# A change to a kernel

A Trainium2 kernel in raw Bass. Each change is traced through the code before it is run; then its result is given, and at the end why.

## The inputs

The reference program's inputs, by name, type and shape:

~~~text
x: float32 [1, 256, 512]
ctx_512: float32 [1, 4096, 128]
L0_xattn_Wq: float32 [2048, 512]
L0_xattn_w_kc_q: float32 [16, 128, 384]
L0_xattn_w_kc_kv: float32 [16, 128, 128]
L0_xattn_W_qr: float32 [16, 384, 64]
L0_xattn_W_kr: float32 [16, 128, 64]
L0_xattn_Wo: float32 [512, 2048]
L0_attn_ln_w: float32 [512]
L0_attn_ln_b: float32 [512]
L0_attn_W_in: float32 [512, 1536]
L0_attn_W_out: float32 [512, 512]
L0_ffn_w1: float32 [1408, 512]
L0_ffn_w2: float32 [512, 1408]
L0_ffn_w3: float32 [1408, 512]
~~~

## The kernel

This version passes the check below. Parts that the changes do not touch are left out, as marked.

~~~python
import concourse.bass as bass
from concourse import mybir
from contextlib import ExitStack
TOK = 256
TT = TOK // 128
DM = 512
DK = DM // 128
KEYS = 4096
DC = 128
XH = 16
HK = 128
DCQ = 384
QC = DCQ // 128
RR = 64
AH = 16
DH = DM // AH
# ... lines 17 to 23 left out
def program(nc, x_in, ctxT, kcos, ksin, qcos, qsin, wq, wkcq, wqr, wkr, wkv, wo,
            ln_w, ln_b, w_q, w_k, w_v, w_out, acos, asin, w1, w2, w3, out):
    f32, f32r, bf16, f16 = mybir.dt.float32, mybir.dt.float32r, mybir.dt.bfloat16, mybir.dt.float16
    ALU, ACT, AX = mybir.AluOpType, mybir.ActivationFunctionType, mybir.AxisListType
    KB = 1024
    EXLAG, LOLAG, AVLAG, CXLAG = 8, 16, 24, 32
    TURN, LAST = 48, 6
    KSCALE, QSCALE, PSCALE = 2.0 ** 15, 2.0 ** 15, 2.0 ** 15
    TINY = 1e-30
    NCH = KEYS // 512
    SPLIT_STEPS = (12, 14, 16, 17, 18, 19, 20, 21, 22, 23)
    PRODUCT_STEPS = (18, 19, 20, 21, 22, 23)
    EARLY = NCH
    STEPS = XH + 6
    QKV_BANK = ((4, 2, 3), (5, 6, 3))
# ... lines 39 to 41 left out
    with ctx:
        A = 16512
        B = A + 64 * KB
        C = B + 32 * KB
        D = C + 32 * KB
        EF = D + 32 * KB
        G = EF + 28 * KB
        def at(name, offset, shape, dt=f32):
            return nc.alloc_sbuf_tensor_at(name, shape, dt, offset=offset)
        WQG = 4
        wkcq_sb = at("wkcq_sb", A, [128, 2, WQG, DCQ])
# ... lines 53 to 68 stand in the diff
        KH = at("KH", B + 16 * KB, [128, KEYS], f16)
        KL = at("KL", B + 24 * KB, [128, KEYS], f16)
        split = at("split", C, [128, 4, 16, 2, 128], f16)
        QF = at("QF", D, [128, XH, TOK])
        pT16 = at("pT16", EF, [128, 4, 8, 2, 128], f16)
        wkv_sb = at("wkv_sb", EF + 16 * KB, [128, XH, HK])
# ... lines 75 to 78 left out
        wo_sb = [at(f"wo_sb{k}", o, [128, XH // 2, DM]) for k, o in enumerate((B, D + 16 * KB))]
        wo_lo = [at(f"wo_lo{k}", o, [128, XH // 2, DM], f32r) for k, o in enumerate((B, D + 16 * KB))]
        wo_hi = at("wo_hi", A, [128, XH, DM], f32r)
        winq_sb = at("winq_sb", C, [128, DK, DM])
        wink_sb = at("wink_sb", C + 8 * KB, [128, DK, DM])
        winv_sb = at("winv_sb", EF, [128, DK, DM])
        wout_sb = at("wout_sb", D, [128, FG, DM])
        h1 = at("h1", A + 54 * KB, [128, TT, DM])
        z1 = at("z1", A + 58 * KB, [128, TT, DM])
# ... lines 88 to 107 left out
        def small(name, shape, dt=f32):
            size = 4 if dt == f32 or dt == f32r else 2
            for n in shape[1:]:
                size *= n
            t = at(name, off[0], shape, dt)
            off[0] += (size + 31) // 32 * 32
            return t
# ... lines 115 to 118 left out
        qcur = at("qcur", shared, [128, 3, 2, TOK], f16)
# ... lines 120 to 127 left out
        qcos_sb = at("qcos_sb", tables, [128, QC * TOK])
        qsin_sb = at("qsin_sb", tables + 3 * KB, [128, QC * TOK])
# ... lines 130 to 137 left out
        nt = small("nt", [128, TT])
        mx = small("mx", [128, 3, 4])
        negm = small("negm", [128, 3])
# ... lines 141 to 149 stand in the diff
        qpart, qtotal, qunscale, qrec, qfac = [at(name, EF + 24 * KB + 64 * k, [128, XH]) for k, name in enumerate(
            ("qpart", "qtotal", "qunscale", "qrec", "qfac"))]
        qback = small("qback", [128, 3])
# ... lines 153 to 170 left out
        ps = ctx.enter_context(nc.psum_tensor("ps", [128, 8 * 512], f32))
        def bank(n, a=0, b=512):
            return ps[:, n * 512 + a:n * 512 + b]
        def sem(name):
            return ctx.enter_context(nc.semaphore(name))
# ... lines 176 to 193 left out
        dve_chain = sem("dve_chain")
# ... lines 195 to 211 left out
        kh_done = sem("kh_done")
        kl_done = sem("kl_done")
        kmul_done = sem("kmul_done")
        kr_done = sem("kr_done")
# ... lines 216 to 222 stand in the diff
        qtotal_done = sem("qtotal_done")
        qtotal_ps = sem("qtotal_ps")
# ... lines 225 to 234 stand in the diff
        qf_done = sem("qf_done")
        qhk_copied = sem("qhk_copied")
        qhk_done = sem("qhk_done")
# ... lines 238 to 240 left out
        qr_copied = sem("qr_copied")
        qr_done = sem("qr_done")
        qrope_done = sem("qrope_done")
# ... lines 244 to 259 left out
        wclip_done = sem("wclip_done")
        win_in = sem("win_in")
        wkv_in = sem("wkv_in")
# ... lines 263 to 269 stand in the diff
        wo_lo_done = sem("wo_lo_done")
        wout_in = sem("wout_in")
        wround_done = sem("wround_done")
# ... lines 273 to 284 left out
        ctx_in = [sem(f"ctx_in{k}") for k in range(2)]
        wo_in = [sem(f"wo_in{k}") for k in range(4)]
# ... lines 287 to 289 left out
        wqr_in = [sem(f"wqr_in{k}") for k in range(2)]
        wq_in = [sem(f"wq_in{k}") for k in range(XH // WQG)]
        def wait(eng, sem, value):
            if not isinstance(value, int) or value > 0:
                eng.wait_ge(sem, value)
        def attention_loop(eng, step, start, end):
# ... lines 296 to 299 left out
            with eng.Fori(2, LAST) as i:
                for s in range(TURN):
# ... lines 302 to 304 left out
        def global_step(i, s):
            return TURN * (i - 1) + 16 + s
# ... lines 307 to 313 left out
            return w[:, 2 * q // WQG % 2, :, first:first + 2 * HK]
        def score_bank(s):
            r, c = s // 8, s % 8 // 2
# ... lines 317 to 322 stand in the diff
            return w[h // (XH // 2)][:, h % (XH // 2), :]
        def k_rows(copy, t, a):
            part = slice(a * DH, (a + 1) * DH)
            return copy(kbd[part, a::HPG, t * 128:(t + 1) * 128], bank(t)[part, :].rearrange("p (g k) -> p g k", g=FG))
        block = ctx.enter_context(nc.Block())
        @block.sync
        def _(sp):
            def load_wq(g):
                if g >= 2:
                    sp.wait_ge(qhk_done, 2 * (g - 1))
# ... lines 333 to 336 left out
                sp.dma_start(wkcq_sb[:, g % 2], wkcq[:, g * WQG:(g + 1) * WQG, :]).then_inc(wkcq_in[g], 16)
            def load_ctx(n):
                if n >= 2:
# ... lines 340 to 371 stand in the diff
            load_wq(3)
            load_ctx(3)
            load_wkcq(3)
            for n in range(4, NCH):
                load_ctx(n)
            sp.wait_ge(qr_done, XH)
            sp.wait_ge(kl_done, NCH)
            for k in range(4):
                key = slice(k * 1024, (k + 1) * 1024)
# ... lines 381 to 391 stand in the diff
            sp.dma_start(acs[:, :, 1], asin).then_inc(lnp_in, 16)
            def turn_row(r):
                for c in range(4):
# ... lines 395 to 397 left out
                    part = split[:, split_slot(r, c // 2), c % 2 * 8:c % 2 * 8 + 8]
                    sp.dma_start_transpose(pT16[:, c].rearrange("p b x q -> p (b x) q"),
# ... lines 400 to 405 stand in the diff
            sp.dma_start(winv_sb[:, :, :], w_v).then_inc(win_in, 16)
            sp.dma_start(w1_sb[:, :], w1).then_inc(w1_in, 16)
# ... lines 408 to 416 left out
        def _(pool):
# ... lines 418 to 420 left out
            for m in (ident, identb):
                nc.gpsimd.affine_select(out=m[:, :], in_=m[:, :], compare_op=ALU.not_equal, fill=1.0, base=0,
# ... lines 423 to 434 stand in the diff
                    query_sum(p - 2)
# ... lines 436 to 444 stand in the diff
                if p != 3:
                    query_sum(p - 2)
            def head_queries(h):
                k = (h + 2) % 3
                pool.wait_ge(qfac_done, 1 if h < 2 else 2)
                wait(pool, scores_done, 8 * (h - 2))
                nc.gpsimd.tensor_scalar(qscaled[:, :], QF[:, h, :], qfac[:, h:h + 1], None, ALU.mult).then_inc(qscaled_done, 1)
                nc.gpsimd.tensor_copy(qback[:, k:k + 1], qunscale[:, h:h + 1]).then_inc(qcur_done, 1)
                pool.wait_ge(qscaled_done, h)
                nc.gpsimd.tensor_copy(qcur[:, k, 0], qscaled[:, :]).then_inc(qcur_done, 1)
                pool.wait_ge(qcur_done, 3 * h - 1)
                nc.gpsimd.tensor_tensor(qcur[:, k, 1], qscaled[:, :], qcur[:, k, 0], ALU.subtract).then_inc(qcur_done, 1)
                pool.wait_ge(qcur_done, 3 * h)
            def context_row(row):
                pool.wait_ge(acc_copied, row + 1)
                nc.gpsimd.tensor_tensor(ctx_rows[:, row, :], acc[:, row % 2, 0], acc[:, row % 2, 1], ALU.add)\
                    .then_inc(ctxc_done, 1)
            pool.wait_ge(qhk_done, XH // 2)
# ... lines 463 to 496 left out
        def _(pe):
            def transposes(dst, src, n, idn=ident):
                for c in range(n):
                    last = nc.tensor.transpose(dst[:, c * 128:(c + 1) * 128], src[:, c * 128:(c + 1) * 128], idn[:, :])
                return last
            def token_transposes(src, first, count):
                for t in range(TT):
                    for c in range(DK):
                        o = ps[:, first * 512 + c * TOK + t * 128:first * 512 + c * TOK + t * 128 + 128]
                        last = nc.tensor.transpose(o, src[:, t, c * 128:(c + 1) * 128], ident[:, :])
                last.then_inc(count, 1)
# ... lines 508 to 510 left out
                                     start=True, stop=True)
            pe.wait_ge(const_done, 4)
# ... lines 513 to 519 stand in the diff
                for a in range(2):
                    last = nc.tensor.matmul(bank(n % 2, a * TOK, (a + 1) * TOK), wkv_sb[:, 2 * n + a, :],
                                            ctx_c[:, 2 * n + a, :], start=True, stop=True)
                last.then_inc(ctxl_ps, 1)
            def output_product(t, h):
# ... lines 525 to 527 left out
                tok = slice(t * 128, (t + 1) * 128)
                nc.tensor.matmul(bank(2 + t), ctxl_hi[:, h, tok], wo_hi[:, h, :], start=(h == 0), stop=False)
                nc.tensor.matmul(bank(2 + t), ctxl_hi[:, h, tok], wo_part(wo_lo, h), start=False, stop=False)
                last = nc.tensor.matmul(bank(2 + t), ctxl_lo[:, h, tok], wo_hi[:, h, :], start=False, stop=(h == XH - 1))
                if h == XH - 1:
                    last.then_inc(xo_done, 1)
            def attention_step(i, s):
                if active(i, s, 0):
# ... lines 536 to 538 left out
                    if j == 0 and r % 2 == 0:
                        if first_row:
                            pe.wait_ge(qcur_first, 3)
                        else:
                            pe.wait_ge(qcur_done, 3 * (3 * i + r // 2 - 2))
                    if first_row:
                        pe.wait_ge(kh_done, j + 1)
                        pe.wait_ge(kl_done, j + 1)
                        if j == 0:
                            pe.wait_ge(qhk_copied, XH // 2)
                            pe.wait_ge(qfac_done, 1)
# ... lines 550 to 553 left out
                    if j % 2 == 0:
                        wait(pe, row_copied, 4 * row + j // 2 - 2)
                    o = bank(score_bank(s) + j % 2)
                    q = [qcur[:, r // 2, x, r % 2 * 128:r % 2 * 128 + 128] for x in range(2)]
                    key = slice(j * 512, (j + 1) * 512)
                    nc.tensor.matmul(o, q[0], KH[:, key], start=True, stop=False)
                    nc.tensor.matmul(o, q[0], KL[:, key], start=False, stop=False)
                    last = nc.tensor.matmul(o, q[1], KH[:, key], start=False, stop=True)
                    if j % 2 == 1:
                        last.then_inc(scores_done, 1)
                if active(i, s, AVLAG):
                    row, r = row_of(i, s, AVLAG)
                    b = (s - AVLAG) % 8
# ... lines 567 to 573 stand in the diff
                        pe.wait_ge(pt_in[b // 2], 16 * row + 16)
                    for k in range(4):
# ... lines 576 to 578 left out
                        last = nc.tensor.matmul(bank(6 + r % 2, 0, 128), VL[:, 4 * b + k, :], p[:, 0, :],
                                                start=False, stop=(b == 7 and k == 3))
                    last.then_inc(av_done, 1)
# ... lines 582 to 584 left out
                    output_product(0, PRODUCT_STEPS.index(s))
            def query_total(k):
# ... lines 587 to 593 stand in the diff
            token_transposes(z0, 0, zT_done)
            for p in range(STEPS):
                if p % 2 == 0 and p < XH:
                    q = p // 2
                    wait(pe, qhk_copied, q)
# ... lines 599 to 601 left out
                    for a in range(2):
                        head = slice(a * HK, (a + 1) * HK)
                        for c in range(DK):
# ... lines 605 to 610 left out
                            last = nc.tensor.matmul(o, lo, hT_hi[:, c, :], start=False, stop=(c == DK - 1))
                    last.then_inc(qhk_done, 1)
                h = p - 2
                if 0 <= h < XH:
# ... lines 615 to 617 left out
                    wait(pe, qrot_done, 5 * (h - 1))
                    for c in range(QC):
                        o = (2 + h % 2 * 2) * 512 + c * TOK
# ... lines 621 to 659 stand in the diff
                    if t == 0 and h == XH // 2:
                        value_product(XH // 2 - 1)
# ... lines 662 to 667 left out
            def project(t, j, chunks=range(DK)):
                w = (wink_sb, winq_sb, winv_sb)[j]
                pe.wait_ge(win_in, 48)
                for c in chunks:
                    if j == 0:
                        pe.wait_ge(hTn_done, t * DK + c + 1)
                    last = nc.tensor.matmul(bank(QKV_BANK[t][j]), hTn[:, c, t * 128:(t + 1) * 128], w[:, c, :],
                                            start=(c == 0), stop=(c == DK - 1))
                if c == DK - 1:
                    last.then_inc(qkv_done, 1)
# ... lines 678 to 697 left out
            def head_scores(u):
# ... lines 699 to 706 left out
                for a in range(2):
                    if u == 0:
                        pe.wait_ge(kbd_done[a], 2 * TT)
                    last = nc.tensor.matmul(bank(4 + u % 2 * 2 + a), qT[:, t, g, :],
# ... lines 711 to 770 left out
            def hidden_transposes(t):
                for k, (a, b) in enumerate(HPARTS):
                    pe.wait_ge(hb_done, 2 * t + k + 1)
                    wait(pe, hT_done, 2 * (t - 1) + k + 1)
                    for c in range(a // 128, b // 128):
                        o = bank(6 + k).bitcast(bf16)[:, c * 128 - a:(c + 1) * 128 - a]
                        last = nc.tensor.transpose(o, hb[:, t, c * 128:(c + 1) * 128], identb[:, :])
# ... lines 778 to 780 left out
            for t in range(TT):
                pe.wait_ge(h2T_done, t + 1)
                for j, w in enumerate((w1b, w3b)):
# ... lines 784 to 787 left out
                    for n in range(3):
                        a, b = n * 512, min((n + 1) * 512, FF)
                        for c in range(DK):
                            last = nc.tensor.matmul(bank(3 * j + n, 0, b - a), h2T[:, t, c * 128:(c + 1) * 128],
# ... lines 792 to 800 left out
            for t in range(TT):
# ... lines 802 to 807 left out
                for k, (a, b) in enumerate(HPARTS):
                    pe.wait_ge(hT_done, 2 * t + k + 1)
                    for c in range(a // 128, b // 128):
                        last = nc.tensor.matmul(bank(t), hT[:, t, c * 128:(c + 1) * 128], w2b[:, c * DM:(c + 1) * DM],
                                                start=(c == 0), stop=(c == FC - 1))
                last.then_inc(down_done, 1)
        @block.scalar
        def _(act):
# ... lines 816 to 821 left out
            def query_weight_high(q):
                act.wait_ge(wq_in[2 * q // WQG], 16)
                wait(act, qhk_done, q - 1)
                nc.scalar.activation(wq_hi[q % 2][:, :, :], wq_pair(wq_sb, q), ACT.Copy).then_inc(wq_hi_done, 1)
# ... lines 826 to 828 left out
            for b in range(2):
                nc.scalar.activation(hT_hi[:, 2 * b:2 * b + 2, :].rearrange("p c t -> p (c t)"), bank(b), ACT.Copy)\
                    .then_inc(hT_hi_done, 1)
            for p in range(STEPS):
                if p % 2 == 1 and p + 3 < XH:
                    query_weight_high((p + 3) // 2)
                if p % 2 == 0 and p < XH:
# ... lines 836 to 874 stand in the diff
            def accumulator_copy(row, par):
                act.wait_ge(av_done, 8 * row + 8)
                wait(act, ctxc_done, row - 1)
                nc.scalar.activation(acc[:, par].rearrange("p x q -> p (x q)"), bank(6 + par, 0, 256), ACT.Identity,
                                     scale=unscale[:, 0:1]).then_inc(acc_copied, 1)
            def attention_step(i, s):
                if s % 8 in (0, 1) and active(i, s, EXLAG):
                    row, r = row_of(i, s, EXLAG)
                    k, half = r % 3, s % 8
                    if half == 0:
                        act.wait_ge(negm_done, row + 1)
                    part = rows[:, k, half * 2048:(half + 1) * 2048]
                    nc.scalar.activation(part, part, ACT.Exp, bias=negm[:, k:k + 1],
                                         accum_out=zpart[:, k, half:half + 1]).then_inc(exp_done, 1)
                if s % 8 == 2 and active(i, s, CXLAG):
                    row, r = row_of(i, s, CXLAG)
                    accumulator_copy(row, r % 2)
                if s % 8 in (3, 4) and active(i, s, EXLAG):
                    row, r = row_of(i, s, EXLAG)
                    k, half = r % 3, s % 8 - 3
                    if half == 0:
                        act.wait_ge(rz_done, row + 1)
                    if isinstance(i, int) and row == 0:
                        act.wait_ge(qr_done, XH)
                    for c in range(2 * half, 2 * half + 2):
                        wait(act, pt_in[c], 16 * (row - 1))
                    nc.scalar.activation(split[:, split_slot(r, half), :, 0, :], rows[:, k, half * 2048:(half + 1) * 2048].rearrange(
                        "p (b k) -> p b k", k=128), ACT.Identity, scale=rz[:, k:k + 1]).then_inc(hi_done, 1)
                if last_turn(i) and s % 2 == 1 and 3 <= s < XH + 1:
                    context_high(s // 2 - 1)
                if last_turn(i) and s in SPLIT_STEPS:
                    output_weight_high(SPLIT_STEPS.index(s))
# ... lines 907 to 918 left out
            def abs_sum(j, c):
# ... lines 920 to 924 left out
                nc.scalar.activation(junk[:, 0:n], wf[:, c * n:(c + 1) * n], ACT.Abs,
                                     accum_out=wpart[:, j, c:c + 1]).then_inc(junk_done, 1)
# ... lines 927 to 1003 left out
        def _(dve):
            chain = [0]
            def link(ins):
                chain[0] += 1
                ins.then_inc(dve_chain, 1)
                dve.wait_ge(dve_chain, chain[0])
            roots, variances = [0], [0]
            def layernorm(src, dst, first=0, end=TT, in_psum=None, copied=None):
                tiles = slice(first, end)
                for t in range(first, end):
                    nc.vector.bn_stats(st[:, t, :], src[:, t, :] if in_psum is None else in_psum).then_inc(dve_chain, 1)
                chain[0] += end - first
                dve.wait_ge(dve_chain, chain[0])
# ... lines 1017 to 1021 left out
                nc.vector.tensor_scalar(ve[:, tiles], mv[:, tiles, 1], EPS, None, ALU.add).then_inc(dve_chain, 1)
                chain[0] += 1
                dve.wait_ge(dve_chain, chain[0])
                dve.wait_ge(sd_done, roots[0])
                link(nc.vector.reciprocal(rs[:, tiles], sd[:, tiles]))
                for t in range(first, end):
                    nc.vector.scalar_tensor_tensor(out=nt[:, t:t + 1], in0=rs[:, t:t + 1], scalar=ve[:, t:t + 1],
                                                   in1=rs[:, t:t + 1], op0=ALU.mult, op1=ALU.mult).then_inc(dve_chain, 1)
                chain[0] += end - first
                dve.wait_ge(dve_chain, chain[0])
                link(nc.vector.tensor_scalar(nt[:, tiles], nt[:, tiles], -0.5, 1.5, ALU.mult, ALU.add))
                link(nc.vector.tensor_tensor(rs[:, tiles], rs[:, tiles], nt[:, tiles], ALU.mult))
                for t in range(first, end):
                    if copied is not None:
# ... lines 1036 to 1043 stand in the diff
                dve.wait_ge(wq_hi_done, q + 1)
                nc.vector.tensor_tensor(wq_pair(wq_lo, q), wq_pair(wq_sb, q), wq_hi[q % 2][:, :, :].bitcast(f32),
                                        ALU.subtract).then_inc(wq_lo_done, 1)
            query_weight_low(0)
            for b in range(2):
                dve.wait_ge(hT_hi_done, b + 1)
                chunks = slice(2 * b, 2 * b + 2)
                nc.vector.tensor_tensor(hT_lo[:, chunks, :].rearrange("p c t -> p (c t)"), bank(b),
                                        hT_hi[:, chunks, :].rearrange("p c t -> p (c t)").bitcast(f32),
                                        ALU.subtract).then_inc(hT_lo_done, 1)
            def context_low(n):
                dve.wait_ge(ctxl_hi_done, n + 1)
                pair = slice(2 * n, 2 * n + 2)
                nc.vector.tensor_tensor(ctxl_lo[:, pair, :].rearrange("p h t -> p (h t)"), bank(n % 2),
                                        ctxl_hi[:, pair, :].rearrange("p h t -> p (h t)").bitcast(f32),
                                        ALU.subtract).then_inc(ctxl_lo_done, 1)
            def output_weight_low(h):
                dve.wait_ge(wo_hi_done, h + 1)
                nc.vector.tensor_tensor(wo_part(wo_lo, h), wo_part(wo_sb, h), wo_hi[:, h, :].bitcast(f32),
                                        ALU.subtract).then_inc(wo_lo_done, 1)
            def row_scale(row, k):
                dve.wait_ge(exp_done, 2 * row + 2)
                nc.vector.tensor_scalar(zsum[:, k:k + 1], zpart[:, k, 0:1], zpart[:, k, 1:2], 1.0 / PSCALE, ALU.add, ALU.mult)\
                    .then_inc(zsum_done, 1)
# ... lines 1068 to 1087 stand in the diff
                dve.wait_ge(qtotal_ps, k + 1)
                link(nc.vector.tensor_scalar(qunscale[:, a:b], bank((1, 7)[k], 0, b - a), TINY, 1.0 / QSCALE, ALU.max, ALU.mult))
                link(nc.vector.reciprocal(qrec[:, a:b], qunscale[:, a:b]))
                nc.vector.tensor_scalar(qfac[:, a:b], qrec[:, a:b], kinv[:, 0:1], None, ALU.mult).then_inc(qfac_done, 1)
            def attention_step(i, s):
                if s % 8 in (0, 2) and active(i, s, LOLAG):
                    row, r = row_of(i, s, LOLAG)
                    k, half = r % 3, s % 8 // 2
                    dve.wait_ge(hi_done, 2 * row + half + 1)
                    nc.vector.scalar_tensor_tensor(out=split[:, split_slot(r, half), :, 1, :],
                                                   in0=rows[:, k, half * 2048:(half + 1) * 2048].rearrange("p (b k) -> p b k", k=128),
                                                   scalar=rz[:, k:k + 1], in1=split[:, split_slot(r, half), :, 0, :],
                                                   op0=ALU.mult, op1=ALU.subtract).then_inc(lo_done, 1)
                if s % 2 == 1 and active(i, s, 0):
                    row, r = row_of(i, s, 0)
                    k, c = r % 3, s % 8 // 2
                    n = 4 * row + c
                    dve.wait_ge(scores_done, n + 1)
                    if isinstance(i, int) and i < 2:
                        if s == 33:
                            dve.wait_ge(qhk_done, XH // 2)
                        if s == 41:
                            dve.wait_ge(kh_done, NCH)
                            dve.wait_ge(kl_done, NCH)
                        if s == 1:
                            dve.wait_ge(qbig_done, XH)
                    nc.vector.tensor_scalar(rows[:, k, c * 1024:(c + 1) * 1024],
                                            ps[:, score_bank(s) * 512:(score_bank(s) + 2) * 512], qback[:, r // 2:r // 2 + 1], None,
                                            ALU.mult, ALU.max, accum_out=mx[:, k, c:c + 1]).then_inc(row_copied, 1)
                    if c == 3:
                        dve.wait_ge(row_copied, n + 1)
                        nc.vector.tensor_reduce(negm[:, k:k + 1], mx[:, k, :], AX.X, ALU.max, negate=True)\
                            .then_inc(negm_done, 1)
                if s % 8 == 3 and active(i, s, EXLAG):
                    row, r = row_of(i, s, EXLAG)
                    row_scale(row, r % 3)
                if last_turn(i) and s % 2 == 1 and 3 <= s < XH + 1:
                    context_low(s // 2 - 1)
                if last_turn(i) and s in SPLIT_STEPS:
                    output_weight_low(SPLIT_STEPS.index(s))
            for p in range(STEPS):
                if p % 2 == 0 and p + 2 < XH:
                    query_weight_low(p // 2 + 1)
                h = p - 2
                if 0 <= h < XH:
# ... lines 1133 to 1141 stand in the diff
                                                qsin_sb[:, a * TOK:(a + 1) * TOK], ALU.mult).then_inc(qrot_done, 1)
                    for a, b in ((0, 64), (64, 0)):
                        nc.vector.tensor_tensor(qrot[a:a + 64, h % 2, 2 * TOK:], ps[b:b + 64, o + 2 * TOK:o + 3 * TOK],
                                                qsin_sb[b:b + 64, 2 * TOK:], ALU.mult).then_inc(qrot_done, 1)
                if p % 2 == 0 and 0 <= (p - 4) // 2 < NCH:
                    n = (p - 4) // 2
# ... lines 1148 to 1175 stand in the diff
            for h in range(len(SPLIT_STEPS), XH):
                if h == 13:
                    context_low(XH // 2 - 1)
                output_weight_low(h)
            for t in range(TT):
                dve.wait_ge(xo_done, t + 1)
                nc.vector.tensor_tensor(x_sb[:, t, :], bank(2 + t), x_sb[:, t, :], ALU.add).then_inc(x1_done, 1)
# ... lines 1183 to 1186 left out
            def rotate(t, j):
                dve.wait_ge(qkn_done, 2 * t + j + 1)
                wait(dve, rot_done, 2 * t + j)
# ... lines 1190 to 1193 left out
                nc.vector.tensor_tensor(a, src, cos, ALU.mult).then_inc(dve_chain, 1)
                for e in range(2):
                    sin = acs[:, t, 1, e::2].unsqueeze(1).broadcast_to([128, AH, ROT // 2])
                    nc.vector.tensor_tensor(b[:, :, e::2], src[:, :, 1 - e::2], sin, ALU.mult).then_inc(dve_chain, 1)
                chain[0] += 3
                dve.wait_ge(dve_chain, chain[0])
                nc.vector.tensor_tensor(src, a, b, ALU.add).then_inc(rot_done, 1)
# ... lines 1201 to 1383 left out
~~~

## The check

Each version is built for the chip and then run in the instruction-level simulator with its race detector on. The run must end, and the outputs must be finite and agree with the reference within bounds. A version can fail by a data race, a semaphore race, a deadlock, NaN or inf, wrong values, a read of memory that it has not written, or a refusal by the build. The simulator fills memory that was never written with NaN and refuses most reads of bytes that still belong to an earlier tile. The race detector takes semaphore waits and drains, with what follows from them, as order. Queue order serves between TensorE's matmuls and transposes, except in the row-tile case below; on another engine it does not order a compute instruction's write after an earlier compute instruction's read, whatever the distance. It also counts as data races, when nothing orders them, two engines on one PSUM bank and 32-partition quadrant, reads included; two matmuls from different row tiles of one tiling mode into one bank and quadrant; and two Pool instructions in which different Q7 cores both read or both write the same 16 partitions, the cores being counted from each operand's start partition. A wait on an engine's compute instruction covers its earlier compute instructions. Most reads of SBUF or PSUM bytes last written under another tensor's name are refused, padding included.

## Change 1, to the kernel above

~~~diff
--- before.py
+++ after.py
@@ -53,16 +53,17 @@
         wq_sb = at("wq_sb", A + 16 * KB, [128, 2, DK, WQG * HK])
         wq_lo = at("wq_lo", A + 16 * KB, [128, 2, DK, WQG * HK], f32r)
         stage = at("stage", A + 36 * KB, [128, 2, 3, 512])
-        qrope = at("qrope", A + 48 * KB, [128, 2, QC * TOK])
-        qrot = at("qrot", A + 54 * KB, [128, 2, QC * TOK])
+        qrot = at("qrot", A + 48 * KB, [128, 2, QC * TOK])
         hT_lo = at("hT_lo", A + 60 * KB, [128, DK, TOK], f32r)
         qhk = at("qhk", B, [128, XH, TOK])
-        wqr_sb = at("wqr_sb", C, [128, 2, XH // 2 * QC, 2 * RR])
+        wqr_sb = at("wqr_sb", C, [128, 2, XH // 2 * QC, RR])
+        qrope = at("qrope", C + 12 * KB, [128, 4, QC * TOK])
         wq_hi = [at(f"wq_hi{k}", C + (24 + 4 * k) * KB, [128, DK, 2 * HK], f32r) for k in range(2)]
         keys = at("keys", D + 16 * KB, [128, KEYS])
         qrT = at("qrT", EF, [128, 2, TOK])
-        absolute = at("absolute", EF + 4 * KB, [128, KEYS // 2], bf16)
-        wkr_sb = at("wkr_sb", EF + 16 * KB, [128, XH, DC])
+        absolute = at("absolute", EF + 4 * KB, [128, 512], bf16)
+        qabsolute = at("qabsolute", EF + 6 * KB, [128, TOK], bf16)
+        wkr_sb = at("wkr_sb", EF + 16 * KB, [128, XH // 2, DC])
         rows = at("rows", A, [128, 3, KEYS])
         VH = at("VH", A + 48 * KB, [128, KEYS // 128, 128], f16)
         VL = at("VL", A + 56 * KB, [128, KEYS // 128, 128], f16)
@@ -141,9 +142,8 @@
         zpart = small("zpart", [128, 3, 2])
         zsum = small("zsum", [128, 3])
         rz = small("rz", [128, 3])
-        kpart = small("kpart", [128, 2])
+        kpart = small("kpart", [128, NCH])
         ksum = small("ksum", [128, 1])
-        kswap = small("kswap", [128, 1])
         kinv = small("kinv", [128, 1])
         kscale = small("kscale", [128, 1])
         unscale = small("unscale", [128, 1])
@@ -216,7 +216,6 @@
         lnp_in = sem("lnp_in")
         lo_done = sem("lo_done")
         kabs_done = sem("kabs_done")
-        keys_in = sem("keys_in")
         kscale_done = sem("kscale_done")
         qpart_done = sem("qpart_done")
         qscaled_done = sem("qscaled_done")
@@ -225,10 +224,10 @@
         qfac_done = sem("qfac_done")
         v_in = sem("v_in")
         negm_done = sem("negm_done")
-        pads_zero = sem("pads_zero")
         prob_done = sem("prob_done")
         qT_done = sem("qT_done")
         qabs_done = sem("qabs_done")
+        qabs_read = sem("qabs_read")
         qbig_done = sem("qbig_done")
         qcur_done = sem("qcur_done")
         qcur_first = sem("qcur_first")
@@ -263,7 +262,6 @@
         wq_hi_done = sem("wq_hi_done")
         wq_lo_done = sem("wq_lo_done")
         wkr_in = sem("wkr_in")
-        wkr_zero = sem("wkr_zero")
         wmagic_done = sem("wmagic_done")
         wmean_done = sem("wmean_done")
         wo_hi_done = sem("wo_hi_done")
@@ -317,6 +315,8 @@
             return (r + 2 + c) % 3 * 2
         def last_turn(i):
             return isinstance(i, int) and i == LAST
+        def absorbed(a):
+            return bank(6, TOK, 2 * TOK) if a == 0 else bank(7, 0, TOK)
         def split_slot(r, half):
             return r % 2 * 2 + half
         def wo_part(w, h):
@@ -340,32 +340,28 @@
                     sp.wait_ge(kr_done, n - 1)
                 blk = slice(n * 512, (n + 1) * 512)
                 s = stage[:, n % 2]
+                sp.dma_start(keys[:, blk], ctxT[:, blk]).then_inc(ctx_in[n % 2], 16)
                 sp.dma_start(s[0:64, 0], ctxT[64:128, blk]).then_inc(ctx_in[n % 2], 16)
                 sp.dma_start(s[64:128, 0], ctxT[0:64, blk]).then_inc(ctx_in[n % 2], 16)
                 sp.dma_start(s[:, 1], kcos[:, blk]).then_inc(ctx_in[n % 2], 16)
                 sp.dma_start(s[:, 2], ksin[:, blk]).then_inc(ctx_in[n % 2], 16)
             def load_wqr(k):
                 part = slice(k * XH // 4 * QC, (k + 1) * XH // 4 * QC)
-                sp.dma_start(wqr_sb[:, 0, part, 0:RR], wqr[:, 0, part]).then_inc(wqr_in[k], 16)
-                sp.dma_start(wqr_sb[:, 1, part, RR:], wqr[:, 1, part]).then_inc(wqr_in[k], 16)
+                sp.dma_start(wqr_sb[:, 0, part], wqr[:, 0, part]).then_inc(wqr_in[k], 16)
+                sp.dma_start(wqr_sb[:, 1, part], wqr[:, 1, part]).then_inc(wqr_in[k], 16)
             sp.dma_start(x_sb[:, :, :], x_in.rearrange("(t p) d -> p t d", p=128)).then_inc(x_loaded, 16)
             load_wq(0)
             load_wkcq(0)
             sp.dma_start(qcos_sb[:, :], qcos).then_inc(qtab_in, 16)
             sp.dma_start(qsin_sb[:, :], qsin).then_inc(qtab_in, 16)
             load_wq(1)
-            sp.wait_ge(pads_zero, 2)
             load_wqr(0)
-            for k in range(2):
-                half_keys = slice(k * KEYS // 2, (k + 1) * KEYS // 2)
-                sp.dma_start(keys[:, half_keys], ctxT[:, half_keys]).then_inc(keys_in, 16)
             load_ctx(0)
-            sp.wait_ge(wkr_zero, 2)
-            sp.dma_start(wkr_sb[0:RR, 0::2, :], wkr[:, 0::2]).then_inc(wkr_in, 16)
-            sp.dma_start(wkr_sb[RR:, 1::2, :], wkr[:, 1::2]).then_inc(wkr_in, 16)
+            sp.dma_start(wkr_sb[0:RR], wkr[:, 0::2]).then_inc(wkr_in, 16)
+            sp.dma_start(wkr_sb[RR:], wkr[:, 1::2]).then_inc(wkr_in, 16)
             load_wkcq(1)
+            load_ctx(1)
             load_wq(2)
-            load_ctx(1)
             load_wkcq(2)
             load_ctx(2)
             load_wqr(1)
@@ -381,11 +377,7 @@
                 sp.dma_start_transpose(VH[:, 8 * k:8 * k + 8, :], KH[:, key]).then_inc(v_in, 16)
                 sp.dma_start_transpose(VL[:, 8 * k:8 * k + 8, :], KL[:, key]).then_inc(v_in, 16)
             sp.wait_ge(qabs_done, XH // 2)
-            sp.dma_start(wkv_sb[:, :, :], wkv).then_inc(wkv_in, 16)
             sp.wait_ge(qbig_done, XH)
-            for k in range(4):
-                part = slice(k % 2 * XH // 4, (k % 2 + 1) * XH // 4)
-                sp.dma_start(wo_sb[k // 2][:, part, :], wo[:, k * XH // 4:(k + 1) * XH // 4, :]).then_inc(wo_in[k], 16)
             sp.dma_start(lnp[:, 0], ln_w).then_inc(lnp_in, 16)
             sp.dma_start(lnp[:, 1], ln_b).then_inc(lnp_in, 16)
             sp.dma_start(acs[:, :, 0], acos).then_inc(lnp_in, 16)
@@ -400,6 +392,11 @@
                                            part.rearrange("p b x k -> p (b x k)")).then_inc(pt_in[c], 16)
             for r in range(2 * XH):
                 turn_row(r)
+                if 1 <= r <= XH:
+                    sp.dma_start(wo_part(wo_sb, r - 1), wo[:, r - 1, :]).then_inc(wo_in[(r - 1) // 4], 16)
+                if XH + 2 <= r < XH + 6:
+                    heads = slice((r - XH - 2) * XH // 4, (r - XH - 1) * XH // 4)
+                    sp.dma_start(wkv_sb[:, heads, :], wkv[:, heads, :]).then_inc(wkv_in, 16)
             sp.wait_ge(av_done, 16 * XH)
             sp.dma_start(wink_sb[:, :, :], w_k).then_inc(win_in, 16)
             sp.dma_start(winq_sb[:, :, :], w_q).then_inc(win_in, 16)
@@ -423,12 +420,10 @@
                                         pattern=[[-1, 128]], channel_multiplier=1).then_inc(const_done, 1)
             nc.gpsimd.memset(ones[:, :], 1.0).then_inc(const_done, 1)
             nc.gpsimd.memset(eps[:, :], EPS).then_inc(const_done, 1)
-            nc.gpsimd.memset(wqr_sb[:, 0, :, RR:], 0.0).then_inc(pads_zero, 1)
-            nc.gpsimd.memset(wqr_sb[:, 1, :, 0:RR], 0.0).then_inc(pads_zero, 1)
             def query_sum(h):
                 if 0 <= h < XH:
                     pool.wait_ge(qrot_done, 5 * (h + 1))
-                    nc.gpsimd.tensor_tensor(qrope[:, h % 2], qrope[:, h % 2], qrot[:, h % 2],
+                    nc.gpsimd.tensor_tensor(qrope[:, h % 4], qrope[:, h % 4], qrot[:, h % 2],
                                             ALU.add).then_inc(qrope_done, 1)
             for p in range(STEPS):
                 if p == 3:
@@ -436,9 +431,7 @@
                 if p % 2 == 1 and 0 <= (p - 3) // 2 < NCH:
                     n = (p - 3) // 2
                     s = stage[:, n % 2]
-                    if n == 0:
-                        pool.wait_ge(kabs_done, 2)
-                    pool.wait_ge(ctx_in[n % 2], 64 * (n // 2 + 1))
+                    pool.wait_ge(ctx_in[n % 2], 80 * (n // 2 + 1))
                     key = keys[:, n * 512:(n + 1) * 512]
                     nc.gpsimd.tensor_tensor(key, key, s[:, 1], ALU.mult).then_inc(kmul_done, 1)
                     nc.gpsimd.tensor_tensor(s[:, 0], s[:, 0], s[:, 2], ALU.mult).then_inc(kmul_done, 1)
@@ -513,7 +506,7 @@
             keep_busy(14, 2)
             def value_product(n):
                 if n == 0:
-                    pe.wait_ge(wkv_in, 16)
+                    pe.wait_ge(wkv_in, 64)
                     pe.wait_ge(row_copied, 8 * XH)
                 pe.wait_ge(ctxc_done, 4 * n + 4)
                 wait(pe, ctxl_lo_done, n - 1)
@@ -567,7 +560,7 @@
                     if isinstance(i, int) and row == 0 and b == 0:
                         pe.wait_ge(v_in, 16 * 8)
                         pe.wait_ge(qfac_done, 2)
-                        pe.wait_ge(qf_done, XH // 2)
+                        pe.wait_ge(qf_done, XH)
                     if b == 0:
                         wait(pe, acc_copied, row - 1)
                     if b % 2 == 0:
@@ -587,7 +580,7 @@
                 heads = ((0, 2), (2, XH))[k]
                 pe.wait_ge(qtotal_done, k + 1)
                 if k == 1:
-                    pe.wait_ge(qf_done, XH // 2)
+                    pe.wait_ge(qpart_done, XH)
                 nc.tensor.matmul(bank((1, 7)[k], 0, heads[1] - heads[0]), ones[:, :], qtotal[:, heads[0]:heads[1]],
                                  start=True, stop=True).then_inc(qtotal_ps, 1)
             pe.wait_ge(z_done, TT)
@@ -621,39 +614,35 @@
                         last = nc.tensor.matmul(ps[:, o:o + TOK], wkcq_sb[:, h // WQG % 2, h % WQG, c * 128:(c + 1) * 128],
                                                 qhk[:, h, :], start=True, stop=True)
                     last.then_inc(qbig_done, 1)
-                if p in (XH + 3, XH + 4):
-                    attention_step(0, 32 + 2 * (p - XH) - 4)
-                    attention_step(0, 32 + 2 * (p - XH) - 3)
-                if p == 8:
-                    query_total(0)
-                h = p - 4
-                if 0 <= h < XH:
+                h = p - 5
+                if h % 2 == 0 and 0 <= h < XH:
                     if h % (XH // 2) == 0:
                         pe.wait_ge(wqr_in[h // (XH // 2)], 32)
-                    pe.wait_ge(qrope_done, h + 1)
-                    if h % 2 == 0:
-                        wait(pe, qr_copied, h // 2)
+                    pe.wait_ge(qrope_done, h + 2)
+                    wait(pe, qpart_done, h - 1)
                     for c in range(QC):
-                        last = nc.tensor.matmul(bank(6, 0, TOK), wqr_sb[:, h % 2, h // 2 * QC + c, :],
-                                                qrope[:, h % 2, c * TOK:(c + 1) * TOK],
-                                                start=(h % 2 == 0 and c == 0), stop=(h % 2 == 1 and c == QC - 1))
-                    last.then_inc(qr_done, 1)
+                        for a in range(2):
+                            last = nc.tensor.matmul(ps[a * RR:(a + 1) * RR, 6 * 512:6 * 512 + TOK],
+                                                    wqr_sb[:, a, h // 2 * QC + c, :],
+                                                    qrope[:, (h + a) % 4, c * TOK:(c + 1) * TOK],
+                                                    start=(c == 0), stop=(c == QC - 1))
+                    last.then_inc(qr_done, 2)
                 n = p - 6
                 if n >= 0 and n % 2 == 0 and n < XH:
                     if n == 0:
                         pe.wait_ge(wkr_in, 32)
                     pe.wait_ge(qr_copied, n // 2 + 1)
-                    wait(pe, qf_done, n // 2)
+                    wait(pe, qpart_done, n)
                     for a in range(2):
-                        last = nc.tensor.matmul(bank(7, a * TOK, (a + 1) * TOK), wkr_sb[:, n + a, :], qrT[:, n // 2 % 2, :],
+                        part = slice(a * RR, (a + 1) * RR)
+                        last = nc.tensor.matmul(absorbed(a), wkr_sb[part, n // 2, :], qrT[part, n // 2 % 2, :],
                                                 start=True, stop=True)
                     last.then_inc(qabs_done, 1)
-                if p == XH + 1:
-                    attention_step(0, 32)
-                    attention_step(0, 33)
-            attention_step(0, 38)
-            query_total(1)
-            attention_step(0, 39)
+            query_total(0)
+            for s in range(TURN - 16, TURN - 16 + EARLY):
+                if s == TURN - 16 + EARLY - 2:
+                    query_total(1)
+                attention_step(0, s)
             attention_loop(pe, attention_step, EARLY, AVLAG)
             for t in range(TT):
                 for h in range(len(PRODUCT_STEPS) if t == 0 else 0, XH):
@@ -836,39 +825,44 @@
                     act.wait_ge(qhk_done, p // 2 + 1)
                     nc.scalar.activation(qhk[:, p:p + 2, :].rearrange("p h t -> p (h t)"), bank(0), ACT.Copy)\
                         .then_inc(qhk_copied, 1)
-                if p == XH - 1:
-                    act.wait_ge(qhk_done, XH // 2)
-                    act.wait_ge(qfac_done, 1)
-                    nc.scalar.activation(qcur[:, 2, 0], QF[:, 0, :], ACT.Identity, scale=qfac[:, 0:1]).then_inc(qcur_first, 1)
-                if p in (1, 2):
-                    act.wait_ge(keys_in, 32)
-                    if p == 2:
-                        act.wait_ge(kabs_done, 1)
-                    nc.scalar.activation(absolute[:, :], keys[:, (p - 1) * KEYS // 2:p * KEYS // 2], ACT.Abs,
-                                         accum_out=kpart[:, p - 1:p]).then_inc(kabs_done, 1)
-                if p % 2 == 0 and 0 <= (p - 4) // 2 < NCH:
-                    n = (p - 4) // 2
-                    act.wait_ge(kr_done, n + 1)
-                    act.wait_ge(kscale_done, 1)
-                    key = slice(n * 512, (n + 1) * 512)
-                    nc.scalar.activation(KH[:, key], keys[:, key], ACT.Identity, scale=kscale[:, 0:1]).then_inc(kh_done, 1)
+                n = p - 6
+                if n >= 0 and n % 2 == 0 and n < XH:
+                    act.wait_ge(qabs_done, n // 2 + 1)
+                    for a in range(2):
+                        nc.scalar.activation(QF[:, n + a, :], absorbed(a), ACT.Copy).then_inc(qf_done, 1)
+                        wait(act, qpart_done, n + a)
+                        nc.scalar.activation(qabsolute[:, :], absorbed(a), ACT.Abs, accum_out=qpart[:, n + a:n + a + 1])\
+                            .then_inc(qpart_done, 1)
                 n = p - 5
                 if n >= 0 and n % 2 == 0 and n < XH:
                     act.wait_ge(qr_done, n + 2)
                     wait(act, qabs_done, n // 2 - 1)
                     nc.scalar.activation(qrT[:, n // 2 % 2, :], bank(6, 0, TOK), ACT.Copy).then_inc(qr_copied, 1)
-                n = p - 6
-                if n >= 0 and n % 2 == 0 and n < XH:
-                    act.wait_ge(qabs_done, n // 2 + 1)
-                    nc.scalar.activation(QF[:, n:n + 2, :].rearrange("p h t -> p (h t)"), bank(7), ACT.Copy)\
-                        .then_inc(qf_done, 1)
+                if p % 2 == 0 and 0 <= (p - 4) // 2 < NCH:
+                    n = (p - 4) // 2
+                    act.wait_ge(kr_done, n + 1)
+                    wait(act, kabs_done, n)
+                    key = slice(n * 512, (n + 1) * 512)
+                    nc.scalar.activation(absolute[:, :], keys[:, key], ACT.Abs, accum_out=kpart[:, n:n + 1])\
+                        .then_inc(kabs_done, 1)
+            def key_high(n):
+                act.wait_ge(kscale_done, 1)
+                key = slice(n * 512, (n + 1) * 512)
+                nc.scalar.activation(KH[:, key], keys[:, key], ACT.Identity, scale=kscale[:, 0:1]).then_inc(kh_done, 1)
+            key_high(0)
+            key_high(1)
+            act.wait_ge(qhk_done, XH // 2)
+            act.wait_ge(qfac_done, 1)
+            nc.scalar.activation(qcur[:, 2, 0], QF[:, 0, :], ACT.Identity, scale=qfac[:, 0:1]).then_inc(qcur_first, 1)
+            for n in range(2, NCH):
+                key_high(n)
             def context_high(n):
                 act.wait_ge(ctxl_ps, n + 1)
                 nc.scalar.activation(ctxl_hi[:, 2 * n:2 * n + 2, :].rearrange("p h t -> p (h t)"), bank(n % 2), ACT.Copy)\
                     .then_inc(ctxl_hi_done, 1)
             def output_weight_high(h):
                 if h % 4 == 0:
-                    act.wait_ge(wo_in[h // 4], 16)
+                    act.wait_ge(wo_in[h // 4], 64)
                 if h in (0, XH // 2):
                     act.wait_ge(lo_done, 4 * XH - 4 if h == 0 else 4 * XH - 2)
                 nc.scalar.activation(wo_hi[:, h, :], wo_part(wo_sb, h), ACT.Copy).then_inc(wo_hi_done, 1)
@@ -1036,8 +1030,6 @@
                         dve.wait_ge(copied, t + 1)
                     nc.vector.tensor_scalar(dst[:, t, :], src[:, t, :], mv[:, t, 0:1], rs[:, t:t + 1],
                                             ALU.subtract, ALU.mult).then_inc(z_done, 1)
-            nc.vector.memset(wkr_sb[RR:, 0::2, :], 0.0).then_inc(wkr_zero, 1)
-            nc.vector.memset(wkr_sb[0:RR, 1::2, :], 0.0).then_inc(wkr_zero, 1)
             dve.wait_ge(x_loaded, 16)
             layernorm(x_sb, z0)
             def query_weight_low(q):
@@ -1068,20 +1060,15 @@
                 dve.wait_ge(zsum_done, row + 1)
                 nc.vector.reciprocal(rz[:, k:k + 1], zsum[:, k:k + 1]).then_inc(rz_done, 1)
             def key_scale():
-                dve.wait_ge(kabs_done, 2)
-                link(nc.vector.tensor_tensor(ksum[:, :], kpart[:, 0:1], kpart[:, 1:2], ALU.add))
-                nc.vector.tensor_copy(kswap[0:64, :], ksum[64:128, :]).then_inc(dve_chain, 1)
-                nc.vector.tensor_copy(kswap[64:128, :], ksum[0:64, :]).then_inc(dve_chain, 1)
-                chain[0] += 2
-                dve.wait_ge(dve_chain, chain[0])
-                link(nc.vector.tensor_tensor(ksum[:, :], ksum[:, :], kswap[:, :], ALU.add))
+                dve.wait_ge(kabs_done, NCH)
+                link(nc.vector.tensor_reduce(ksum[:, :], kpart[:, :], AX.X, ALU.add))
                 link(nc.vector.tensor_scalar(kinv[:, :], ksum[:, :], TINY, 1.0 / KSCALE, ALU.max, ALU.mult))
                 nc.vector.reciprocal(kscale[:, :], kinv[:, :]).then_inc(kscale_done, 1)
                 nc.vector.tensor_scalar(unscale[:, :], kinv[:, :], 1.0 / PSCALE, None, ALU.mult).then_inc(kscale_done, 1)
                 dve.wait_ge(kscale_done, 2)
             def query_part(k):
                 heads = slice(*((0, 2), (2, XH))[k])
-                dve.wait_ge(qpart_done, (1, XH // 2)[k])
+                dve.wait_ge(qpart_done, (2, XH)[k])
                 nc.vector.tensor_scalar(qtotal[:, heads], qpart[:, heads], kinv[:, 0:1], None, ALU.mult).then_inc(qtotal_done, 1)
             def query_factor(k):
                 a, b = ((0, 2), (2, XH))[k]
@@ -1133,9 +1120,10 @@
                     if h == 0:
                         dve.wait_ge(qtab_in, 32)
                     dve.wait_ge(qbig_done, h + 1)
-                    wait(dve, qr_done, h - 1)
+                    wait(dve, qr_done, h - 3)
+                    wait(dve, qrope_done, h - 1)
                     o = (2 + h % 2 * 2) * 512
-                    nc.vector.tensor_tensor(qrope[:, h % 2], ps[:, o:o + QC * TOK], qcos_sb[:, :], ALU.mult)\
+                    nc.vector.tensor_tensor(qrope[:, h % 4], ps[:, o:o + QC * TOK], qcos_sb[:, :], ALU.mult)\
                         .then_inc(qrot_done, 1)
                     for a, b in ((0, 1), (1, 0)):
                         nc.vector.tensor_tensor(qrot[:, h % 2, a * TOK:(a + 1) * TOK], ps[:, o + b * TOK:o + (b + 1) * TOK],
@@ -1148,28 +1136,30 @@
                     dve.wait_ge(kmul_done, 2 * n + 2)
                     key = slice(n * 512, (n + 1) * 512)
                     nc.vector.tensor_tensor(keys[:, key], keys[:, key], stage[:, n % 2, 0], ALU.add).then_inc(kr_done, 1)
-                    if n == 0:
-                        key_scale()
-                    dve.wait_ge(kh_done, n + 1)
-                    nc.vector.scalar_tensor_tensor(out=KL[:, key], in0=keys[:, key], scalar=kscale[:, 0:1], in1=KH[:, key],
-                                                   op0=ALU.mult, op1=ALU.subtract).then_inc(kl_done, 1)
-                if p in (XH + 2, XH + 3, XH + 4):
-                    attention_step(0, 32 + 2 * (p - XH) - 3)
-                n = p - 6
-                if n >= 0 and n % 2 == 0 and n < XH:
-                    dve.wait_ge(qf_done, n // 2 + 1)
-                    nc.vector.tensor_reduce(qpart[:, n:n + 2], QF[:, n:n + 2, :], AX.X, ALU.add,
-                                            apply_absolute_value=True).then_inc(qpart_done, 1)
-                if p == 7:
-                    query_part(0)
-                if p == 9:
-                    query_factor(0)
-                    link(nc.vector.tensor_copy(qback[:, 2:3], qunscale[:, 0:1]))
-                if p == XH:
-                    dve.wait_ge(qcur_first, 1)
-                    nc.vector.scalar_tensor_tensor(out=qcur[:, 2, 1], in0=QF[:, 0, :], scalar=qfac[:, 0:1], in1=qcur[:, 2, 0],
-                                                   op0=ALU.mult, op1=ALU.subtract).then_inc(qcur_first, 2)
+            def key_low(n):
+                key = slice(n * 512, (n + 1) * 512)
+                dve.wait_ge(kh_done, n + 1)
+                nc.vector.scalar_tensor_tensor(out=KL[:, key], in0=keys[:, key], scalar=kscale[:, 0:1], in1=KH[:, key],
+                                               op0=ALU.mult, op1=ALU.subtract).then_inc(kl_done, 1)
+            key_scale()
+            query_part(0)
+            key_low(0)
+            query_factor(0)
+            link(nc.vector.tensor_copy(qback[:, 2:3], qunscale[:, 0:1]))
+            key_low(1)
+            dve.wait_ge(qcur_first, 1)
+            nc.vector.scalar_tensor_tensor(out=qcur[:, 2, 1], in0=QF[:, 0, :], scalar=qfac[:, 0:1], in1=qcur[:, 2, 0],
+                                           op0=ALU.mult, op1=ALU.subtract).then_inc(qcur_first, 2)
+            key_low(2)
+            key_low(3)
+            attention_step(0, 33)
             query_part(1)
+            key_low(4)
+            key_low(5)
+            attention_step(0, 35)
+            key_low(6)
+            key_low(7)
+            attention_step(0, 37)
             attention_step(0, 39)
             query_factor(1)
             attention_loop(dve, attention_step, EARLY, AVLAG)
~~~

### Trace

**Step 1. The hunks in order.**
- Layout: `qrot` moves to A+48K; `qrope` gets 4 slots at C+12K; `wqr_sb` loses padding; `absolute` shrinks; `qabsolute` is new; `wkr_sb` has 8 slots with both partition halves used.
- `kpart` gets 8 columns; `kswap` goes.
- `keys_in`, `pads_zero`, `wkr_zero` go; `qabs_read` arrives.
- `absorbed(a)`: bank 6 upper half, bank 7 lower half.
- SP: keys per block in `ctx_in` (80), `load_ctx(1)` earlier, unpadded loads, wo and wkv inside the row loop.
- Pool: memsets and the `kabs_done` wait go, `qrope` is mod 4.
- PE: wqr by column tiles per pair, wkr by row tiles, early attention after the loop.
- ACT: QF copy and Abs sum from PSUM, key sums per block, `key_high` after the loop.
- DVE: `key_scale` over 8 columns, `key_low` and early steps after the loop.

**Step 2. Space.** `wqr_sb` is 2·24·64·4 = 12 KiB, C to C+12K. `qrope` is 4·768·4 = 12 KiB, to C+24K, where `wq_hi` starts. `stage` ends at A+48K; `qrot` is 6 KiB, to A+54K. `qrT` takes 2 KiB, `absolute` 1 KiB at EF+4K, `qabsolute` 512 B at EF+6K. `wkr_sb` is 4 KiB at EF+16K. Nothing live collides among the printed names, and the ranges lie inside those previously used.

**Step 3. Is everything read also written?** The two wqr DMAs cover both halves of `wqr_sb`. `wkr_sb[0:RR]` gets the even heads and `wkr_sb[RR:]` the odd ones, so all 128 partitions are filled. `kpart` gets columns 0 to 7 before `kabs_done` 8. No padding is read.

**Step 4. wqr matmuls.** K=128, M=64, outputs at partitions 0 and 64 of bank 6. Two groups are open at once, with `start=(c == 0)`. The Trainium skill's PSUM page says that groups in different quadrants of one bank are independent; these use quadrants 0-1 and 2-3. They are column tiles of one row tile, so no row-tile conflict arises.

**Step 5. wkr matmuls.** K=64 at partitions 0 and 64 are different row tiles. Do they share a bank? a=0 writes bank 6, a=1 writes bank 7. They do not, and each bank keeps its own row tile across trips.

**Step 6. Bank 6 hand-over.** h=0, p=5: qr written, `qr_done`=2. ACT p=5 waits 2 and copies. PE p=6 waits `qr_copied` 1, then writes absorbed(0). ACT p=6 copies and sums it: `qpart_done` 1. PE h=2, p=7 waits `qpart_done` h-1=1, so both ACT reads of bank 6 are over, and the earlier qrT copy too. Middle, h=8: waits 7, which is n=6, a=0. Last, h=14: waits 13, which is n=12, a=0. Bank 7: n=2 waits `qpart_done` 2, both halves read. ACT reading bank 7 meanwhile does not meet bank 6. The `start=True` of either clears only finished groups.

**Step 7. `qrope` and `qrot` reuse.** DVE h=4 waits `qr_done` 1; the count jumps 0 to 2, so slots 0 and 1 are read. h=6 waits 3, met at 4, pair (2,3). h=15 waits 12, pair (10,11), covering slot 11%4=3. `qrot[h%2]` waits `qrope_done` h-1, so sum h-2 has ended. PE waits `qrope_done` h+2, up to 16.

**Step 8. ACT scratch.** `qabsolute` is rewritten only after `wait(act, qpart_done, n + a)`; `absolute` after `kabs_done` n. `qrT` slot at n=4 waits `qabs_done` 1, the reader of n=0. Output columns are distinct. Does the bf16 junk output lower the sum? The ScalarE tables page says the accumulator adds fp32 results.

**Step 9. Keys.** Five DMAs of 16 make 80; Pool waits 80·(n//2+1). Reload n waits `kr_done` n-1, after block n-2 was used; DVE had waited `kmul_done`, so Pool's reads are covered. The scale is now the sum of absolute rotated keys in a partition; each |key| is at most that sum, so |KH| stays at most 2^15, within fp16. `kinv` multiplies queries and `unscale`, so scale cancels in the same partition. `tensor_reduce` reads [128,8] into [128,1].

**Step 10. Loop deadlock?** DVE at p=h+2 needs `qr_done` h-3: for even h that pair is PE trip h+1, earlier. SP: `load_wq(2)` needs `qhk_done` 2, `load_ctx(2)` needs `kr_done` 1 from DVE p=4, `load_ctx(3)` needs 2 from p=6, each earlier than its consumer at Pool p=7 and 9. The wkcq wait is left out; trips before head 8 use already loaded slots. ACT p=4 waits `kr_done` 1, which DVE posts after Pool p=3. No cycle.

**Step 11. Tail deadlock?** DVE: `kabs_done` 8, `kscale_done`, `query_part(0)` on `qpart_done` 2, `key_low(0)` on ACT `key_high(0)`. PE `query_total(0)` gets `qtotal_done` 1; DVE posts `qfac_done` 1; `key_low(1)` needs `key_high(1)`, issued before ACT's `qfac_done` wait. ACT posts `qcur_first` 1, DVE brings it to 3. PE steps 32, 33 need kl 2, given. Steps 34, 35 need 4: `key_low(3)` precedes DVE step 33. Steps 36, 37 need 6, before DVE step 35 needs `scores_done` 2, met. `query_total(1)` needs `qtotal_done` 2, posted after DVE step 33. Step 38 needs `row_copied` 1 and kl 7; step 39 needs kl 8, before DVE 37. It runs through.

**Step 12. Banks in the tail.** Score banks are 0/1, 2/3, 4/5, 0/1. Bank 1 holds the first total: PE waits `qfac_done` 1, after DVE's read. Banks 2 to 5 held query products: PE waited `qrope_done` 16, which needs `qrot_done` 80, all of DVE's reads. Bank 7 for total 1 follows `qpart_done` 16, and AV waits `qfac_done` 2 and `qf_done` 16, a count that is now 16.

**Step 13. Buffers taken over.** Row 0 has r=4, k=1: A+16K to A+32K, the wq area, guarded by `qhk_done` 8 at s=33. Row 1 takes the stage after kh and kl are full. `split` over `wqr_sb` and `qrope`: ACT waits `qr_done` 16 at row 0. VH over `qrot`: SP waits `qr_done` 16, which implies Pool's sums. `pT16` over `qrT` and the ACT scratch: that turn_row waits on the low halves is left out in lines 395 to 397, but the `split` data it moves comes after those ACT instructions.

**Step 14. wo and wkv.** r=1..16 load head r-1, four per semaphore, 64 waited. B was `qhk`, released by `qbig_done` 16; D+16K was keys, released by `kl_done` 8, with ACT's key reads before `kh_done`. wkv loads at r=18..21 make 64, over `wkr_sb` after `qabs_done` 8, ending at EF+24K just below `qpart`. Neither is used before the last turn.

**Step 15. QF readers.** Pool h=1 waits `qfac_done` 1, which follows `qpart_done` 2, after both QF copies. h≥2 follow `qpart_done` 16. ACT's own read of QF[0] follows `qfac_done`.

**Step 16. Weighing.** No fault found. The riskiest new access is the PE write of bank 6 beside ACT's reads of absorbed(0); `wait(pe, qpart_done, h - 1)` closes it. What remains is risk in unseen lines. The forecast is a pass.

Verdict before the run: it passes the check (chance of passing: 84 in 100).

### Result

The version passed the check. It also gave the right result on a Trainium2 chip.

## Why change 1 passed

A near version failed with a data race:

~~~text
PsumBankConflict: PSUM bank conflict (core 0): PE WRITE(ps) and the earlier Activation READ(ps) both use PSUM bank 6, partitions 0-31, and nothing orders them: the earlier instruction is Activation instruction #17 and engine PE is only synchronized with Activation instructions through #14.
Prior Instruction I-3476 : ACT Activation out=[dt.bfloat16@qabsolute_63_set:[[256, 128], [1, 256]], dt.float32@qpart_139_set:[[16, 128], [1, 1]]] in=[dt.float32@ps_set+3328:[[4096, 128], [1, 256]], 0, 1, 0] func=ActivationFunctionType.Abs  update:S[qpart_done]++1
[cut]
~~~

From that version to this one:

~~~diff
--- before.py
+++ after.py
@@ -620,5 +620,5 @@
                         pe.wait_ge(wqr_in[h // (XH // 2)], 32)
                     pe.wait_ge(qrope_done, h + 2)
-                    wait(pe, qpart_done, h - 2)
+                    wait(pe, qpart_done, h - 1)
                     for c in range(QC):
                         for a in range(2):
~~~

Bank 6 serves twice. Columns 0 to 255 take the wqr product for `qrT`, and `absorbed(0)` at columns 256 to 511 takes the wkr product, which ACT reads twice: a Copy into `QF`, then an Abs sum counted by `qpart_done`. The next pair's wqr matmuls write both 64-partition halves of that bank. Disjoint columns do not help: the check and the Trainium skill's PSUM page both forbid two engines on one bank and quadrant together.

`wait(pe, qpart_done, h - 1)` keeps it right. Before pair h, the Abs of `absorbed(0)` for n = h-2 is increment number h-1. For h=2 that is 1, for h=14 it is 13. ACT's earlier `QF` copy and `qrT` copy are covered with it.

The near version had h-2. At h=2 the helper drops a wait for 0; at h=4 a count of 2 shows only the n=0 sums, while n=2's first sum is number 3. The message names an ACT Abs reading `ps` at 3328 = 6·512+256, which is `absorbed(0)`, with `qpart_done` as its update, against a PE write to bank 6, partitions 0-31. That write is likely the a=0 wqr matmul of a following pair. PE was ordered only through Activation #14, and the Abs is #17. The one-line edit supplies the missing order.

The trace in hindsight. The forecast was right. Step 6 decided it: it recounted `qpart_done` at h=2, 8 and 14 as 1, 7 and 13, each the a=0 sum of the previous pair, and step 16 named the same access and line. Step 10 (the wkcq wait) and step 13 (waits in the row transfers) rested partly on left-out lines; the pass settles both for the simulator. The correct result on the chip agrees, without proving those orders there. The near version's chip behaviour is not run.

To carry over. When two engines take turns on different columns of one PSUM bank, count which increment marks the last read before each next write, at the first trip too, where a helper that skips a wait for 0 can remove the order altogether.
